# A change to a kernel

A Trainium2 kernel in raw Bass. Each change is traced through the code before it is run; then its result is given, and at the end why.

## The inputs

The reference program's inputs, by name, type and shape:

~~~text
dense_ctx: float32 [512, 16]
ids: int32 [512, 40]
tbl_0: float32 [1000, 64]
tbl_1: float32 [1000, 64]
tbl_2: float32 [1250, 64]
tbl_3: float32 [1000, 64]
tbl_4: float32 [1000, 64]
tbl_5: float32 [125000, 64]
tbl_6: float32 [12500, 64]
tbl_7: float32 [1000, 64]
tbl_8: float32 [12500, 64]
tbl_9: float32 [125000, 64]
tbl_10: float32 [125000, 64]
tbl_11: float32 [12500, 64]
tbl_12: float32 [1000, 64]
tbl_13: float32 [1000, 64]
tbl_14: float32 [1250, 64]
tbl_15: float32 [1250, 64]
tbl_16: float32 [12500, 64]
tbl_17: float32 [1000, 64]
tbl_18: float32 [12500, 64]
tbl_19: float32 [12500, 64]
tbl_20: float32 [1250, 64]
tbl_21: float32 [1000, 64]
tbl_22: float32 [1000, 64]
tbl_23: float32 [1000, 64]
tbl_24: float32 [12500, 64]
tbl_25: float32 [1250, 64]
tbl_26: float32 [1000, 64]
tbl_27: float32 [1250, 64]
tbl_28: float32 [1000, 64]
tbl_29: float32 [1000, 64]
tbl_30: float32 [1000, 64]
tbl_31: float32 [1000, 64]
tbl_32: float32 [1000, 64]
tbl_33: float32 [1000, 64]
tbl_34: float32 [1250, 64]
tbl_35: float32 [1250, 64]
tbl_36: float32 [1000, 64]
tbl_37: float32 [1000, 64]
tbl_38: float32 [12500, 64]
tbl_39: float32 [1000, 64]
W_top1: float32 [796, 512]
b_top1: float32 [512]
W_top2: float32 [512, 256]
b_top2: float32 [256]
W_top3: float32 [256, 1]
L0_rec_W: float32 [780, 64, 64]
~~~

## The kernel

This version passes the check below.

~~~python
from contextlib import ExitStack
import numpy as np
import concourse.bass as bass
from concourse import mybir
ALU = mybir.AluOpType
ACT = mybir.ActivationFunctionType
F32 = mybir.dt.float32
I32 = mybir.dt.int32
P = 128
B = 512
BT = B // P
F = 40
D = 64
NP = F // 2
N_DENSE = 16
N1, N2 = 512, 256
M1, M2 = N1 // P, N2 // P
ONE_HOT_PAIRS = (0, 2, 4, 6)
ONE_HOT_FIELDS = (0, 1, 3, 4, 7, 12, 13, 17)
TABLE_ROWS = 1000
TK = 8
KEPT = ((1, 3, 5, 7), (8, 9, 10, 11))
KEPT_PAIRS = KEPT[0] + KEPT[1]
ROWS_FROM = (8, 16)
ROW_PROD_SLOTS = (4, 2)
ROW_W_SLOTS = 2
ROW_SUMS = 16
ROW_EVERY = 2.0
CHUNK = 8
W_SLOTS = 4
Y_SLOTS = 3
G_UNITS = 8
ROW_SLOTS = 4
ROUND = 4
ROW_LAG = 2
BANK_ROUNDS = 8
SUM_LAG = 3
MIX_SLOTS = 2
LEAD = 5
EARLY_JOBS = {0: [("look", 0), ("look", 2), ("turn", 1)], 3: [("look", 4), ("turn", 3)], 11: [("turn", 5)],
              16: [("look", 6)]}
EARLY_PAIRS = 7
TK_STEP = 2
TK_STEPS = TK // TK_STEP
ROWS_AT = {0: [(n, i) for n in range(2) for i in range(TK_STEPS)] + [(2, 0), (2, 1)], 1: [(2, 2)], 2: [(2, 3)],
           4: [(3, 0)], 7: [(3, 1)], 10: [(3, 2)], 13: [(3, 3)]}
PARTIAL_PAIRS = 2
PARTIAL_EVERY = 4
SPACER = 128
PACED_FROM = 12
def plan_order():
    one_hot, others = list(ONE_HOT_FIELDS), [f for f in range(F) if f not in ONE_HOT_FIELDS]
    return [(one_hot if p // 2 in ONE_HOT_PAIRS else others).pop(0) for p in range(F)]
ORDER = plan_order()
GATHERED = [k for k in range(NP) if k not in ONE_HOT_PAIRS]
def plan_units():
    units = []
    for k in range(1, NP):
        own = [("cross", m, k) for m in range(k) if not any(k >= ROWS_FROM[q] and m in KEPT[q] for q in range(2))]
        if k % 4 == 3:
            own.insert(min(k, 6), ("inner", k // 4))
        units += own
    start = units.index(("cross", 0, ROWS_FROM[0]))
    behind = [[] for _ in units]
    for i in range(BT * (NP - ROWS_FROM[0])):
        k, bt = ROWS_FROM[0] + i // BT, i % BT
        behind[max(start + int(ROW_EVERY * i), units.index(("cross", 0, k)) + 2 * bt)].append(("rows", k, bt, 0))
    for k in range(ROWS_FROM[1], NP):
        for bt in range(BT):
            behind[units.index(("cross", 0, k)) + 2 * bt + 1].append(("rows", k, bt, 1))
    units = [u for unit, more in zip(units, behind) for u in [unit] + more]
    return units, {k: units.index(("cross", 0, k)) for k in range(1, NP)}
UNITS, FIRST = plan_units()
STEPS = len(UNITS)
SUMMED = [s for s, u in enumerate(UNITS) if u[0] != "rows"]
ROWED, ROWED_POOL = ([s for s, u in enumerate(UNITS) if u[0] == "rows" and u[3] == q] for q in range(2))
NUMBER = {s: n for units in (SUMMED, ROWED, ROWED_POOL) for n, s in enumerate(units)}
CHUNKS = -(-len(SUMMED) // CHUNK)
ROUNDS = -(-len(SUMMED) // ROUND)
EARLY_BANKS = 2 * PARTIAL_PAIRS
ROW_BANKS = (EARLY_BANKS - 1, EARLY_BANKS + 1)
BANKS = EARLY_BANKS + 3
ROW_GROUPS = NP - ROWS_FROM[0]
GROUPS_IN_BANK = P // ROW_SUMS
LAST_UNITS = len(SUMMED) - ROUND * (ROUNDS - 1)
DENSE_ROW = 16
Z_TURN_AT = ROWED[BT * GROUPS_IN_BANK - 1] + 8
assert STEPS == 195 and ROUNDS == EARLY_BANKS * BANK_ROUNDS + 1 and LAST_UNITS == ROUND - 1
assert ROW_SUMS * (NP - ROWS_FROM[0] + NP - ROWS_FROM[1]) == 2 * P
INNER_AT = {u[1]: s for s, u in enumerate(UNITS) if u[0] == "inner"}
def pairs_of(s):
    unit = UNITS[s]
    if unit[0] == "cross":
        _, m, k = unit
        return [(h, h, hh, 2 * m + h, 2 * k + hh) for h in range(2) for hh in range(2)]
    a = 4 * unit[1]
    return [(n % 2, n // 2, n % 2 ^ n // 2, 2 * (a + n) + n % 2, 2 * (a + n) + 1 - n % 2) for n in range(4)]
def w_columns(s, bank, half):
    at = bank if UNITS[s][0] == "inner" else half
    return slice(D * at, D * at + D)
def bank_of_round(r):
    return (0, 1, 2, EARLY_BANKS, BANKS - 1)[r // BANK_ROUNDS]
def z_row(s, bank, half):
    r, u = divmod(NUMBER[s], ROUND)
    return bank_of_round(r), 32 * u + 4 * (r % BANK_ROUNDS) + 2 * bank + half
def row_pairs(k, q):
    return [(h, 2 * n + hh, 2 * k + h, 2 * m + hh) for h in range(2) for n, m in enumerate(KEPT[q]) for hh in range(2)]
def row_sum(k, q, h, n):
    return ROW_SUMS * (k - ROWS_FROM[q] + ROW_GROUPS * q) + ROW_SUMS // 2 * h + n
ROW_UNITS = [(k, q) for q in range(2) for k in range(ROWS_FROM[q], NP)]
def plan_jobs():
    jobs_at = [[] for _ in range(STEPS)]
    for at, jobs in EARLY_JOBS.items():
        jobs_at[at] += jobs
    for k in range(EARLY_PAIRS, NP):
        jobs_at[FIRST[k] - LEAD].append(("turn", k))
    for q, s in INNER_AT.items():
        jobs_at[max(FIRST[4 * q + 3], s - 6)].append(("mix", q))
    for pair in range(PARTIAL_PAIRS):
        at = SUMMED[ROUND * BANK_ROUNDS * (2 + pair) - 1] + SUM_LAG + 3
        if pair == 1:
            at = max(at, Z_TURN_AT + 4)
        for m in range(M1):
            while any(job[0] == "turn" for jobs in jobs_at[at - PARTIAL_EVERY + 1:at + PARTIAL_EVERY] for job in jobs):
                at += 1
            jobs_at[at].append(("partial", pair, m))
            at += PARTIAL_EVERY
    jobs_at[Z_TURN_AT].append(("z_turn", 0))
    jobs_at[STEPS - 2].append(("z_turn", 1))
    return jobs_at
JOBS_AT = plan_jobs()
JOBS = [job for at in JOBS_AT for job in at]
TURNS = [job for job in JOBS if job[0] != "mix"]
TURN_SEQ = {job: n for n, job in enumerate(TURNS)}
EARLY_TURNS = sum(job[0] != "mix" for job in JOBS_AT[0])
TURN_BANK = [2 * Y_SLOTS - n if n < EARLY_TURNS else 2 * Y_SLOTS for n in range(len(TURNS))]
ON_DVE = [job[0] == "partial" and job[1] > 0 for job in TURNS]
LOOKS = [job[1] for job in TURNS if job[0] == "look"]
def plan_row_groups():
    at = []
    for k, q in ROW_UNITS:
        j, units = k - ROWS_FROM[q], (ROWED, ROWED_POOL)[q]
        free = units[BT * (j - ROW_W_SLOTS + 1) - 1] if j >= ROW_W_SLOTS else FIRST[EARLY_PAIRS - 1 if q == 0 else ROWS_FROM[1] - 2]
        at.append(max(c for c in range(CHUNKS) if c < W_SLOTS or SUMMED[CHUNK * (c - W_SLOTS + 1) - 1] <= free))
    return at
ROW_GROUP_AT = plan_row_groups()
assert LOOKS == list(ONE_HOT_PAIRS)
def round_at(s):
    last = s - SUM_LAG
    if last >= 0 and UNITS[last][0] != "rows" and NUMBER[last] % ROUND == ROUND - 1:
        return NUMBER[last] // ROUND
    return None
def last_of_round(r):
    return SUMMED[min(ROUND * r + ROUND, len(SUMMED)) - 1]
def dlrm_tower(nc, ids, ids_one_hot, row_numbers, small_tables, tables, dense_t, w_units, w_rows, w1, b1, w2, b2, w3, out):
    ctx = ExitStack()
    with ctx:
        def sb(name, shape, dt=F32):
            return ctx.enter_context(nc.sbuf_tensor(name, shape, dt))
        def ps(name, shape):
            return ctx.enter_context(nc.psum_tensor(name, shape, F32))
        def sem(name):
            return ctx.enter_context(nc.semaphore(name))
        ids_sb = sb("ids_sb", [P, BT, F], I32)
        ident = sb("ident", [P, P])
        selector = sb("selector", [P, 62])
        rows = sb("rows", [P, ROW_SLOTS, BT, 2 * D])
        kept = sb("kept", [P, 2, BT, 4, 2 * D])
        x = sb("x", [P, NP, B])
        numbers = sb("numbers", [P, TK])
        w_sb = sb("w_sb", [P, W_SLOTS, CHUNK * P])
        prod = sb("prod", [P, 2 * G_UNITS, B])
        z_sb = sb("z_sb", [P, BANKS, B])
        w3_sb = sb("w3_sb", [P, M2])
        b1_sb = sb("b1_sb", [P, M1])
        b2_sb = sb("b2_sb", [P, M2])
        x_mix = sb("x_mix", [P, MIX_SLOTS, 2, B])
        spacer = sb("spacer", [P, SPACER])
        with nc.sbuf_tensor("one_hot", [P, 2, TK, B], F32) as one_hot, \
                nc.sbuf_tensor("table", [P, len(LOOKS), 2, TK, D], F32) as table:
            pass
        row_prod = [sb("row_prod", [P, ROW_PROD_SLOTS[0], 2, B]), sb("row_prod_pool", [P, ROW_PROD_SLOTS[1], 2, B])]
        w_rows_sb = sb("w_rows_sb", [P, 2, ROW_W_SLOTS, B])
        z_rows = sb("z_rows", [P, BT, 2 * P])
        w1_sb = sb("w1_sb", [P, BANKS, N1])
        w2_sb = sb("w2_sb", [P, M1, N2])
        partial_sb = sb("partial_sb", [P, M1 - 1, B])
        partial = [partial_sb[:, m, :] for m in range(M1 - 1)] + [z_sb[:, 0, :]]
        ids_all = x[:, NP - 2 * len(LOOKS):NP, :].bitcast(I32)
        h1_sb = prod[:, 0:M1, :]
        h2_sb = prod[:, M1:M1 + M2, :]
        y_sb = prod[0:1, M1 + M2, :]
        y_ps = ps("y_ps", [P, Y_SLOTS, 2, B])
        z_ps = ps("z_ps", [P, B])
        t_ps = ps("t_ps", [P, B])[:]
        def turn_ps(n):
            bank = TURN_BANK[n]
            return t_ps if bank == 2 * Y_SLOTS else y_ps[:, bank // 2, bank % 2, :]
        h1_ps = [y_ps[:, m // 2, m % 2, :] for m in range(M1)]
        h2_ps = [y_ps[:, 2, m, :] for m in range(M2)]
        out_ps = t_ps[0:1, :]
        ids_loaded = sem("ids_loaded")
        gathered = [sem(f"gathered{s}") for s in range(len(KEPT_PAIRS) + ROW_SLOTS)]
        w_rows_loaded = [[sem(f"w_rows_loaded{q}_{s}") for s in range(ROW_W_SLOTS)] for q in range(2)]
        w_loaded = [sem(f"w_loaded{s}") for s in range(W_SLOTS)]
        table_loaded = [sem(f"table_loaded{n}") for n in range(len(LOOKS))]
        looked_loaded = [sem(f"looked_loaded{n}") for n in range(len(LOOKS))]
        numbers_loaded = sem("numbers_loaded")
        w1_loaded = sem("w1_loaded")
        mlp_loaded = sem("mlp_loaded")
        dense_loaded = sem("dense_loaded")
        ident_zeroed = sem("ident_zeroed")
        ident_ready = sem("ident_ready")
        spaced = sem("spaced")
        selector_zeroed = sem("selector_zeroed")
        selector_ready = sem("selector_ready")
        z_zeroed = sem("z_zeroed")
        one_hot_made = sem("one_hot_made")
        one_hot_used = sem("one_hot_used")
        turned = sem("turned")
        turn_on_act = sem("turn_on_act")
        turn_on_dve = sem("turn_on_dve")
        mixed = sem("mixed")
        y_ready = sem("y_ready")
        prod_ready = sem("prod_ready")
        round_summed = sem("round_summed")
        rows_summed = sem("rows_summed")
        rows_halved = sem("rows_halved")
        rows_by_pool = sem("rows_by_pool")
        z_saved = sem("z_saved")
        h1_summed = sem("h1_summed")
        h1_added = sem("h1_added")
        h1_ready = sem("h1_ready")
        h2_summed = sem("h2_summed")
        h2_ready = sem("h2_ready")
        out_summed = sem("out_summed")
        out_ready = sem("out_ready")
        out_stored = sem("out_stored")
        def rows_of(n):
            kept_pairs = len(KEPT_PAIRS)
            if n < kept_pairs:
                return n, 1
            return kept_pairs + (n - kept_pairs) % ROW_SLOTS, (n - kept_pairs) // ROW_SLOTS + 1
        def rows_ap(n, bt):
            place, _ = rows_of(n)
            if n < len(KEPT_PAIRS):
                return kept[:, place // 4, bt, place % 4, :]
            return rows[:, place - len(KEPT_PAIRS), bt, :]
        def wait_turn_done(eng, n):
            if ON_DVE[n]:
                eng.wait_ge(turn_on_dve, sum(ON_DVE[:n + 1]))
            else:
                eng.wait_ge(turn_on_act, n + 1 - sum(ON_DVE[:n + 1]))
        def wait_x(eng, k):
            wait_turn_done(eng, TURN_SEQ["look" if k in ONE_HOT_PAIRS else "turn", k])
        block = ctx.enter_context(nc.Block())
        @block.sync
        def _(sp):
            def load_weights(c):
                if c >= W_SLOTS:
                    sp.wait_ge(y_ready, SUMMED[CHUNK * (c - W_SLOTS + 1) - 1] + 1)
                sp.dma_start(w_sb[:, c % W_SLOTS, :], w_units[c]).then_inc(w_loaded[c % W_SLOTS], 16)
            def load_row_weights(n):
                k, q = ROW_UNITS[n]
                j, units = k - ROWS_FROM[q], (ROWED, ROWED_POOL)[q]
                if j >= ROW_W_SLOTS:
                    sp.wait_ge(y_ready, units[BT * (j - ROW_W_SLOTS + 1) - 1] + 1)
                else:
                    sp.wait_ge(turned, TURN_SEQ["look", LOOKS[-1]] + 1)
                sp.dma_start(w_rows_sb[:, q, j % ROW_W_SLOTS, :],
                             w_rows[n]).then_inc(w_rows_loaded[q][j % ROW_W_SLOTS], 16)
            def load_ids(n):
                for h in range(2):
                    sp.dma_start(ids_all[:, 2 * n + h, :], ids_one_hot[2 * n + h:2 * n + h + 1, :].to_broadcast([P, B])
                                 ).then_inc(looked_loaded[n], 16)
            def load_tables(n):
                for h in range(2):
                    sp.dma_start(table[:, n, h, :, :], small_tables[2 * n + h]).then_inc(table_loaded[n], 16)
            sp.dma_start(numbers[:], row_numbers).then_inc(numbers_loaded, 16)
            load_ids(0)
            sp.dma_start(ids_sb[:], ids.rearrange("(t p) f -> p t f", p=P)).then_inc(ids_loaded, 16)
            load_tables(0)
            load_ids(1)
            load_tables(1)
            load_weights(0)
            for n in range(2, len(LOOKS)):
                load_ids(n)
                load_tables(n)
            for c in range(1, CHUNKS):
                load_weights(c)
                for n in range(len(ROW_UNITS)):
                    if ROW_GROUP_AT[n] == c:
                        load_row_weights(n)
                if c == 5:
                    sp.wait_ge(z_zeroed, 1)
                    sp.dma_start(z_sb[DENSE_ROW:DENSE_ROW + N_DENSE, BANKS - 1, :],
                                 dense_t).then_inc(dense_loaded, 16)
                if c == 9:
                    sp.dma_start(w1_sb[:], w1).then_inc(w1_loaded, 16)
                if c == 11:
                    sp.dma_start(w2_sb[:], w2).then_inc(mlp_loaded, 16)
                    sp.dma_start(w3_sb[:], w3).then_inc(mlp_loaded, 16)
                    sp.dma_start(b1_sb[:], b1).then_inc(mlp_loaded, 16)
                    sp.dma_start(b2_sb[:], b2).then_inc(mlp_loaded, 16)
            sp.wait_ge(out_ready, 1)
            sp.dma_start(out.rearrange("b o -> o b"), y_sb).then_inc(out_stored, 16)
            sp.wait_ge(out_stored, 16)
        @block.gpsimd
        def _(pool):
            pool.memset(ident[:], 0.0).then_inc(ident_zeroed, 1)
            pool.wait_ge(ident_zeroed, 1)
            pool.affine_select(out=ident[:], in_=ident[:], compare_op=ALU.not_equal, fill=1.0, base=0,
                               pattern=[[-1, P]], channel_multiplier=1).then_inc(ident_ready, 1)
            def sum_rows(s):
                _, k, bt, q = UNITS[s]
                n, first = NUMBER[s], row_sum(k, q, 0, 0)
                prods = row_prod[1][:, n % ROW_PROD_SLOTS[1]].rearrange("p h (n e) -> p (h n) e", e=D)
                pool.wait_ge(prod_ready, s + 1)
                for level in range(5):
                    half = D >> level + 1
                    pool.tensor_tensor(prods[:, :, 0:half], prods[:, :, 0:half], prods[:, :, half:2 * half],
                                       ALU.add).then_inc(rows_halved, 1)
                    pool.wait_ge(rows_halved, 5 * n + level + 1)
                pool.tensor_tensor(z_rows[:, bt, first:first + ROW_SUMS], prods[:, :, 0], prods[:, :, 1],
                                   ALU.add).then_inc(rows_by_pool, 1)
            pool.wait_ge(ids_loaded, 16)
            summed = 0
            for n, k in enumerate(GATHERED):
                place, use = rows_of(n)
                if use > 1:
                    pool.wait_ge(turned, TURN_SEQ["turn", GATHERED[n - ROW_SLOTS]] + 1)
                for i in range(2 * BT):
                    h, bt = divmod(i, BT)
                    f = ORDER[2 * k + h]
                    if (at := 2 * BT * n + i) > 0:
                        pool.memset(spacer[:], 0.0).then_inc(spaced, 1)
                        pool.wait_ge(spaced, at)
                    if k >= PACED_FROM:
                        pace = FIRST[k - 2] + i * (FIRST[k - 1] - FIRST[k - 2]) // (2 * BT)
                        while summed < len(ROWED_POOL) and ROWED_POOL[summed] + 3 <= pace:
                            sum_rows(ROWED_POOL[summed])
                            summed += 1
                        pool.wait_ge(y_ready, pace)
                    pool.indirect_dma_start(
                        rows_ap(n, bt)[:, h * D:(h + 1) * D], None, tables[f],
                        bass.IndirectOffsetOnAxis(ap=ids_sb[:, bt, f:f + 1], axis=0),
                    ).then_inc(gathered[place], 16)
            for s in ROWED_POOL[summed:]:
                sum_rows(s)
        @block.scalar
        def _(act):
            def copy_turn(job):
                n = TURN_SEQ[job]
                if job[0] == "partial" and job[1]:
                    return
                act.wait_ge(turned, n + 1)
                if job[0] in ("look", "turn"):
                    act.activation(x[:, job[1], :], turn_ps(n), ACT.Copy).then_inc(turn_on_act, 1)
                elif job[0] == "z_turn":
                    act.activation(z_sb[:, ROW_BANKS[job[1]], :], turn_ps(n), ACT.Copy).then_inc(turn_on_act, 1)
                else:
                    act.activation(partial[job[2]], turn_ps(n), ACT.Copy).then_inc(turn_on_act, 1)
            def mix(q):
                if q >= MIX_SLOTS:
                    act.wait_ge(prod_ready, INNER_AT[q - MIX_SLOTS] + 1)
                for n in range(4):
                    k, into, other = 4 * q + n, D * (n % 2 ^ n // 2), D * (1 - n % 2)
                    wait_x(act, k)
                    act.activation(x_mix[into:into + D, q % MIX_SLOTS, n // 2, :], x[other:other + D, k, :],
                                   ACT.Copy).then_inc(mixed, 1)
            def save_bank(r):
                act.wait_ge(round_summed, r + 1)
                act.activation(z_sb[:, bank_of_round(r), :], z_ps[:], ACT.Copy).then_inc(z_saved, 1)
            def sum_rows(s):
                _, k, bt, q = UNITS[s]
                act.wait_ge(prod_ready, s + 1)
                for h in range(2):
                    for n in range(ROW_SUMS // 2):
                        own = row_prod[0][:, NUMBER[s] % ROW_PROD_SLOTS[0], h, D * n:D * n + D]
                        column = row_sum(k, q, h, n)
                        ins = act.activation(own, own, ACT.Copy, accum_out=z_rows[:, bt, column:column + 1])
                ins.then_inc(rows_summed, 1)
            for s in range(STEPS):
                for job in JOBS_AT[s]:
                    if job[0] == "mix":
                        mix(job[1])
                    else:
                        copy_turn(job)
                if (r := round_at(s)) is not None and r % BANK_ROUNDS == BANK_ROUNDS - 1:
                    save_bank(r)
                if s - ROW_LAG in ROWED:
                    sum_rows(s - ROW_LAG)
            save_bank(ROUNDS - 1)
            act.wait_ge(mlp_loaded, 64)
            for m in range(M1):
                act.wait_ge(h1_added, m + 1)
                act.activation(h1_sb[:, m, :], partial[m], ACT.Relu, bias=b1_sb[:, m:m + 1]).then_inc(h1_ready, 1)
            for m in range(M2):
                act.wait_ge(h2_summed, m + 1)
                act.activation(h2_sb[:, m, :], h2_ps[m], ACT.Relu, bias=b2_sb[:, m:m + 1]).then_inc(h2_ready, 1)
            act.wait_ge(out_summed, 1)
            act.activation(y_sb, out_ps, ACT.Copy).then_inc(out_ready, 1)
        @block.vector
        def _(dve):
            dve.memset(selector[:], 0.0).then_inc(selector_zeroed, 1)
            dve.memset(z_sb[:, BANKS - 1, :], 0.0).then_inc(z_zeroed, 1)
            dve.wait_ge(selector_zeroed, 1)
            for n in range(2):
                dve.memset(selector[D * n:D * n + D, 30 + n:31 + n], 1.0).then_inc(selector_ready, 1)
            def make_rows(n, step):
                if n == 0 and step == 0:
                    dve.wait_ge(numbers_loaded, 16)
                if step == 0:
                    dve.wait_ge(looked_loaded[n], 32)
                if n > 0 and step < TK_STEPS - 1:
                    dve.wait_ge(one_hot_used, (TK_STEPS - 1) * (n - 1) + step + 1)
                elif n > 0:
                    dve.wait_ge(turned, TURN_SEQ["look", LOOKS[n - 1]] + 1)
                for k in range(TK_STEP * step, TK_STEP * step + TK_STEP):
                    for h in range(2):
                        ins = dve.tensor_scalar(one_hot[:, h, k, :], ids_all[:, 2 * n + h, :],
                                                numbers[:, k:k + 1], None, ALU.is_equal)
                ins.then_inc(one_hot_made, 1)
            def add_partial(job):
                n = TURN_SEQ[job]
                dve.wait_ge(turned, n + 1)
                dve.tensor_tensor(partial[job[2]], turn_ps(n), partial[job[2]], ALU.add).then_inc(turn_on_dve, 1)
            def multiply(s):
                unit, n = UNITS[s], NUMBER[s]
                if unit[0] == "rows":
                    q = unit[3]
                    if n >= ROW_PROD_SLOTS[q]:
                        dve.wait_ge((rows_summed, rows_by_pool)[q], n - ROW_PROD_SLOTS[q] + 1)
                    if n == 0:
                        for place in range(4 * q, 4 * q + 4):
                            dve.wait_ge(gathered[place], 16 * 2 * BT)
                    leaf = kept[:, q, unit[2]:unit[2] + 1, :, :].rearrange("p o n d -> p o (n d)")
                    dve.wait_ge(y_ready, s + 1)
                    dve.tensor_tensor(row_prod[q][:, n % ROW_PROD_SLOTS[q]], y_ps[:, s % Y_SLOTS],
                                      leaf.to_broadcast([P, 2, B]), ALU.mult).then_inc(prod_ready, 1)
                    return
                if n >= G_UNITS:
                    dve.wait_ge(round_summed, (n - G_UNITS) // ROUND + 1)
                if unit[0] == "cross":
                    if unit[1] == 0:
                        wait_x(dve, unit[2])
                    leaf = x[:, unit[2]:unit[2] + 1, :].to_broadcast([P, 2, B])
                else:
                    dve.wait_ge(mixed, 4 * unit[1] + 4)
                    leaf = x_mix[:, unit[1] % MIX_SLOTS, :, :]
                at = 2 * (n % G_UNITS)
                dve.wait_ge(y_ready, s + 1)
                dve.tensor_tensor(prod[:, at:at + 2, :], y_ps[:, s % Y_SLOTS], leaf, ALU.mult).then_inc(prod_ready, 1)
            for s in range(STEPS):
                for n, step in ROWS_AT.get(s, ()):
                    make_rows(n, step)
                for job in JOBS_AT[s]:
                    if job[0] == "partial" and job[1]:
                        add_partial(job)
                multiply(s)
            for m in range(M1):
                dve.wait_ge(h1_summed, m + 1)
                dve.tensor_tensor(partial[m], h1_ps[m], partial[m], ALU.add).then_inc(h1_added, 1)
        @block.tensor
        def _(pe):
            def look_up(pair, dst):
                n = LOOKS.index(pair)
                pe.wait_ge(table_loaded[n], 32)
                for k in range(TK):
                    if k % TK_STEP == 0:
                        pe.wait_ge(one_hot_made, TK_STEPS * n + k // TK_STEP + 1)
                    for h in range(2):
                        ins = pe.matmul(dst[D * h:D * h + D, :], table[:, n, h, k, :], one_hot[:, h, k, :],
                                        start=(k == 0), stop=(k == TK - 1))
                    if k == TK - 1:
                        ins.then_inc(turned, 1)
                    elif k % TK_STEP == TK_STEP - 1:
                        ins.then_inc(one_hot_used, 1)
            def turn(job):
                n = TURN_SEQ[job]
                dst = turn_ps(n)
                if TURN_BANK[n] in TURN_BANK[:n]:
                    wait_turn_done(pe, max(i for i in range(n) if TURN_BANK[i] == TURN_BANK[n]))
                if job[0] == "look":
                    look_up(job[1], dst)
                elif job[0] == "turn":
                    at = GATHERED.index(job[1])
                    place, use = rows_of(at)
                    pe.wait_ge(gathered[place], 16 * 2 * BT * use)
                    for bt in range(BT):
                        ins = pe.transpose(dst[:, P * bt:P * bt + P], rows_ap(at, bt), ident[:])
                    ins.then_inc(turned, 1)
                elif job[0] == "z_turn":
                    own = slice(P * job[1], P * job[1] + P)
                    pe.wait_ge(rows_summed, BT * (ROW_GROUPS if job[1] else GROUPS_IN_BANK))
                    if job[1]:
                        pe.wait_ge(rows_by_pool, len(ROWED_POOL))
                    for bt in range(BT):
                        ins = pe.transpose(dst[:, P * bt:P * bt + P], z_rows[:, bt, own], ident[:])
                    ins.then_inc(turned, 1)
                else:
                    _, pair, m = job
                    if m == 0:
                        if pair == 0:
                            pe.wait_ge(w1_loaded, 16)
                        pe.wait_ge(z_saved, 2 + pair)
                        if pair == 1:
                            wait_turn_done(pe, TURN_SEQ["z_turn", 0])
                    for b in (2 * pair, 2 * pair + 1):
                        ins = pe.matmul(dst, w1_sb[:, b, P * m:P * m + P], z_sb[:, b, :],
                                        start=(b % 2 == 0), stop=(b % 2 == 1))
                    ins.then_inc(turned, 1)
            def multiply(s):
                unit, c = UNITS[s], NUMBER[s] // CHUNK
                if unit[0] == "rows":
                    if unit[2] == 0:
                        j, q = unit[1] - ROWS_FROM[unit[3]], unit[3]
                        pe.wait_ge(w_rows_loaded[q][j % ROW_W_SLOTS], 16 * (j // ROW_W_SLOTS + 1))
                elif NUMBER[s] % CHUNK == 0:
                    pe.wait_ge(w_loaded[c % W_SLOTS], 16 * (c // W_SLOTS + 1))
                if s >= Y_SLOTS:
                    pe.wait_ge(prod_ready, s - Y_SLOTS + 1)
                elif any(bank // 2 == s for bank in TURN_BANK[:EARLY_TURNS]):
                    wait_turn_done(pe, max(n for n in range(EARLY_TURNS) if TURN_BANK[n] // 2 == s))
                at, slot = P * (NUMBER[s] % CHUNK), s % Y_SLOTS
                low, high = slice(0, D), slice(D, P)
                if unit[0] == "rows":
                    _, k, bt, q = unit
                    for h, own in enumerate((low, high)):
                        ins = pe.matmul(y_ps[:, slot, h, :], x[own, k, P * bt:P * bt + P],
                                        w_rows_sb[own, q, (k - ROWS_FROM[q]) % ROW_W_SLOTS, :], start=True, stop=True)
                    ins.then_inc(y_ready, 1)
                    return
                if unit[0] == "cross":
                    _, m, k = unit
                    if m == 0:
                        wait_x(pe, k)
                    if k == 1:
                        wait_x(pe, 0)
                    for h, own in enumerate((low, high)):
                        ins = pe.matmul(y_ps[:, slot, h, :], w_sb[own, c % W_SLOTS, at:at + P], x[own, m, :],
                                        start=True, stop=True)
                    ins.then_inc(y_ready, 1)
                    return
                for bank in range(2):
                    for h, own in enumerate((low, high)):
                        ins = pe.matmul(y_ps[(low, high)[h ^ bank], slot, bank, :],
                                        w_sb[own, c % W_SLOTS, at + D * bank:at + D * bank + D],
                                        x[own, 4 * unit[1] + 2 * bank + h, :], start=True, stop=True)
                ins.then_inc(y_ready, 1)
            def sum_round(r):
                units = range(ROUND * r, min(ROUND * r + ROUND, len(SUMMED)))
                pe.wait_ge(prod_ready, last_of_round(r) + 1)
                if r == 0:
                    pe.wait_ge(selector_ready, 2)
                elif r % BANK_ROUNDS == 0:
                    pe.wait_ge(z_saved, r // BANK_ROUNDS)
                row = 4 * (r % BANK_ROUNDS)
                for n in range(2):
                    for u in units:
                        last = n == 1 and (r % BANK_ROUNDS == BANK_ROUNDS - 1 or u + ROUND >= len(SUMMED))
                        q = 32 * (u % ROUND)
                        ins = pe.matmul(z_ps[q:q + 32, :], selector[:, 30 - row - 2 * n:62 - row - 2 * n],
                                        prod[:, 2 * (u % G_UNITS) + n, :],
                                        start=(n == 0 and row == 0), stop=last)
                if r == ROUNDS - 1:
                    pe.wait_ge(dense_loaded, 16)
                    ins = pe.matmul(z_ps[32 * LAST_UNITS:32 * LAST_UNITS + 32, :], ident[:, 0:32], z_sb[:, BANKS - 1, :],
                                    start=True, stop=True)
                ins.then_inc(round_summed, 1)
            def first_layer(b, m):
                if m == 0 and b == ROW_BANKS[1]:
                    wait_turn_done(pe, TURN_SEQ["z_turn", 1])
                elif m == 0:
                    pe.wait_ge(z_saved, 4 if b == EARLY_BANKS else 5)
                return pe.matmul(h1_ps[m], w1_sb[:, b, P * m:P * m + P], z_sb[:, b, :],
                                 start=(b == EARLY_BANKS), stop=(b == BANKS - 1))
            pe.wait_ge(ident_ready, 1)
            for s in range(STEPS):
                for job in JOBS_AT[s]:
                    if job[0] != "mix":
                        turn(job)
                multiply(s)
                if (r := round_at(s)) is not None:
                    sum_round(r)
            for r in range(ROUNDS - 1):
                if last_of_round(r) + SUM_LAG >= STEPS:
                    sum_round(r)
            assert STEPS % Y_SLOTS == 0
            pe.wait_ge(prod_ready, STEPS - 2)
            for m in range(2):
                first_layer(EARLY_BANKS, m)
            sum_round(ROUNDS - 1)
            pe.wait_ge(prod_ready, STEPS)
            for b in range(EARLY_BANKS, BANKS):
                for m in range(2 if b == EARLY_BANKS else 0, M1):
                    ins = first_layer(b, m)
                    if b == BANKS - 1:
                        ins.then_inc(h1_summed, 1)
            pe.wait_ge(mlp_loaded, 64)
            for k in range(M1):
                pe.wait_ge(h1_ready, k + 1)
                for m in range(M2):
                    ins = pe.matmul(h2_ps[m], w2_sb[:, k, P * m:P * m + P], h1_sb[:, k, :],
                                    start=(k == 0), stop=(k == M1 - 1))
                    if k == M1 - 1:
                        ins.then_inc(h2_summed, 1)
            for k in range(M2):
                pe.wait_ge(h2_ready, k + 1)
                ins = pe.matmul(out_ps, w3_sb[:, k:k + 1], h2_sb[:, k, :], start=(k == 0), stop=(k == M2 - 1))
            ins.then_inc(out_summed, 1)
def pair_numbers():
    return {p: n for n, p in enumerate(zip(*np.triu_indices(F, k=1)))}
def lay_out_units(w):
    number = pair_numbers()
    laid = np.zeros((CHUNKS, P, CHUNK, P), w.dtype)
    for s in SUMMED:
        c, at = divmod(NUMBER[s], CHUNK)
        for rows, bank, half, i, j in pairs_of(s):
            i, j = ORDER[i], ORDER[j]
            m = w[number[(i, j)]] if i < j else w[number[(j, i)]].T
            laid[c, D * rows:D * rows + D, at, w_columns(s, bank, half)] = m
    return laid.reshape(CHUNKS, P, CHUNK * P)
def lay_out_rows(w):
    number = pair_numbers()
    laid = np.zeros((len(ROW_UNITS), P, B), w.dtype)
    for at, (k, q) in enumerate(ROW_UNITS):
        for h, n, i, j in row_pairs(k, q):
            i, j = ORDER[i], ORDER[j]
            laid[at, D * h:D * h + D, D * n:D * n + D] = w[number[(i, j)]] if i < j else w[number[(j, i)]].T
    return laid
def lay_out_top1(w):
    number = pair_numbers()
    laid = np.zeros((P, BANKS, N1), w.dtype)
    for s in SUMMED:
        for _, bank, half, i, j in pairs_of(s):
            z_bank, row = z_row(s, bank, half)
            i, j = ORDER[i], ORDER[j]
            laid[row, z_bank] = w[number[(min(i, j), max(i, j))]]
    for k, q in ROW_UNITS:
        for h, n, i, j in row_pairs(k, q):
            z_bank, row = divmod(row_sum(k, q, h, n), P)
            i, j = ORDER[i], ORDER[j]
            laid[row, ROW_BANKS[z_bank]] = w[number[(min(i, j), max(i, j))]]
    dense_row = 32 * LAST_UNITS + DENSE_ROW
    laid[dense_row:dense_row + N_DENSE, BANKS - 1] = w[len(number):]
    return laid
def lay_out_table(t):
    laid = np.zeros((P * TK, D), t.dtype)
    laid[:TABLE_ROWS] = t
    return laid.reshape(P, TK, D)
def kernel(**inputs):
    import concourse.bacc as _bacc
    from concourse.bass_utils import run_bass_kernel_spmd as _run
    a = {name: np.ascontiguousarray(x) for name, x in inputs.items()}
    gathered = [f for f in range(F) if f not in ONE_HOT_FIELDS]
    arrays = {
        "in_ids": a["ids"],
        "in_ids_one_hot": np.ascontiguousarray(a["ids"][:, ONE_HOT_FIELDS].T),
        "in_row_numbers": np.arange(P * TK, dtype=np.float32).reshape(P, TK),
        "in_small_tables": np.stack([lay_out_table(a[f"tbl_{f}"]) for f in ONE_HOT_FIELDS]),
        **{f"in_tbl_{f}": a[f"tbl_{f}"] for f in gathered},
        "in_dense_t": np.ascontiguousarray(a["dense_ctx"].T),
        "in_w_units": lay_out_units(a["L0_rec_W"]),
        "in_w_rows": lay_out_rows(a["L0_rec_W"]),
        "in_w1": lay_out_top1(a["W_top1"]),
        "in_b1": np.ascontiguousarray(a["b_top1"].reshape(M1, P).T),
        "in_w2": np.ascontiguousarray(a["W_top2"].reshape(M1, P, N2).transpose(1, 0, 2)),
        "in_b2": np.ascontiguousarray(a["b_top2"].reshape(M2, P).T),
        "in_w3": np.ascontiguousarray(a["W_top3"].reshape(M2, P).T),
    }
    nc = _bacc.Bacc("TRN2", target_bir_lowering=False, num_devices=1)
    ap = {name: nc.dram_tensor(name, x.shape, mybir.dt.from_np(x.dtype), kind="ExternalInput").ap()
          for name, x in arrays.items()}
    out = nc.dram_tensor("out_y", (B, 1), F32, kind="ExternalOutput").ap()
    dlrm_tower(nc, ap["in_ids"], ap["in_ids_one_hot"], ap["in_row_numbers"], ap["in_small_tables"],
               {f: ap[f"in_tbl_{f}"] for f in gathered}, ap["in_dense_t"], ap["in_w_units"], ap["in_w_rows"],
               ap["in_w1"], ap["in_b1"], ap["in_w2"], ap["in_b2"], ap["in_w3"], out)
    r = _run(nc, [arrays], core_ids=[0])
    return r.results[0]["out_y"]
~~~

## The check

Each version is built for the chip and then run in the instruction-level simulator with its race detector on. The run must end, and the outputs must be finite and agree with the reference within bounds. A version can fail by a data race, a semaphore race, a deadlock, NaN or inf, wrong values, a read of memory that it has not written, or a refusal by the build. The simulator fills memory that was never written with NaN and refuses most reads of bytes that still belong to an earlier tile.

## Change 1, to the kernel above

~~~diff
--- before.py
+++ after.py
@@ -21,11 +21,11 @@
 TK = 8
 KEPT = ((1, 3, 5, 7), (8, 9, 10, 11))
 KEPT_PAIRS = KEPT[0] + KEPT[1]
-ROWS_FROM = (8, 16)
+ROWS_FROM = (9, 16)
 ROW_PROD_SLOTS = (4, 2)
 ROW_W_SLOTS = 2
 ROW_SUMS = 16
-ROW_EVERY = 2.0
+ROW_EVERY = (2.5, 1.8)
 CHUNK = 8
 W_SLOTS = 4
 Y_SLOTS = 3
@@ -61,10 +61,14 @@
             own.insert(min(k, 6), ("inner", k // 4))
         units += own
     start = units.index(("cross", 0, ROWS_FROM[0]))
+    before_pool = units.index(("cross", 0, ROWS_FROM[1])) - start
     behind = [[] for _ in units]
     for i in range(BT * (NP - ROWS_FROM[0])):
         k, bt = ROWS_FROM[0] + i // BT, i % BT
-        behind[max(start + int(ROW_EVERY * i), units.index(("cross", 0, k)) + 2 * bt)].append(("rows", k, bt, 0))
+        at = ROW_EVERY[0] * i
+        if at > before_pool:
+            at = before_pool + ROW_EVERY[1] * (i - before_pool / ROW_EVERY[0])
+        behind[max(start + int(at), units.index(("cross", 0, k)) + 2 * bt)].append(("rows", k, bt, 0))
     for k in range(ROWS_FROM[1], NP):
         for bt in range(BT):
             behind[units.index(("cross", 0, k)) + 2 * bt + 1].append(("rows", k, bt, 1))
@@ -85,8 +89,9 @@
 LAST_UNITS = len(SUMMED) - ROUND * (ROUNDS - 1)
 DENSE_ROW = 16
 Z_TURN_AT = ROWED[BT * GROUPS_IN_BANK - 1] + 8
-assert STEPS == 195 and ROUNDS == EARLY_BANKS * BANK_ROUNDS + 1 and LAST_UNITS == ROUND - 1
-assert ROW_SUMS * (NP - ROWS_FROM[0] + NP - ROWS_FROM[1]) == 2 * P
+assert STEPS == 195 and ROUNDS == EARLY_BANKS * BANK_ROUNDS + 2 and LAST_UNITS == ROUND - 1
+ROW_COLUMNS = ROW_SUMS * (NP - ROWS_FROM[0] + NP - ROWS_FROM[1])
+assert P < ROW_COLUMNS <= 2 * P
 INNER_AT = {u[1]: s for s, u in enumerate(UNITS) if u[0] == "inner"}
 def pairs_of(s):
     unit = UNITS[s]
@@ -109,7 +114,7 @@
     return ROW_SUMS * (k - ROWS_FROM[q] + ROW_GROUPS * q) + ROW_SUMS // 2 * h + n
 ROW_UNITS = [(k, q) for q in range(2) for k in range(ROWS_FROM[q], NP)]
 def plan_jobs():
-    jobs_at = [[] for _ in range(STEPS)]
+    jobs_at = [[] for _ in range(STEPS + 1)]
     for at, jobs in EARLY_JOBS.items():
         jobs_at[at] += jobs
     for k in range(EARLY_PAIRS, NP):
@@ -126,7 +131,7 @@
             jobs_at[at].append(("partial", pair, m))
             at += PARTIAL_EVERY
     jobs_at[Z_TURN_AT].append(("z_turn", 0))
-    jobs_at[STEPS - 2].append(("z_turn", 1))
+    jobs_at[STEPS].append(("z_turn", 1))
     return jobs_at
 JOBS_AT = plan_jobs()
 JOBS = [job for at in JOBS_AT for job in at]
@@ -137,12 +142,15 @@
 ON_DVE = [job[0] == "partial" and job[1] > 0 for job in TURNS]
 LOOKS = [job[1] for job in TURNS if job[0] == "look"]
 def plan_row_groups():
-    at = []
-    for k, q in ROW_UNITS:
+    groups = []
+    for n, (k, q) in enumerate(ROW_UNITS):
         j, units = k - ROWS_FROM[q], (ROWED, ROWED_POOL)[q]
-        free = units[BT * (j - ROW_W_SLOTS + 1) - 1] if j >= ROW_W_SLOTS else FIRST[EARLY_PAIRS - 1 if q == 0 else ROWS_FROM[1] - 2]
-        at.append(max(c for c in range(CHUNKS) if c < W_SLOTS or SUMMED[CHUNK * (c - W_SLOTS + 1) - 1] <= free))
-    return at
+        free = FIRST[EARLY_PAIRS - 1 if q == 0 else ROWS_FROM[1] - 2]
+        if j >= ROW_W_SLOTS:
+            free = units[BT * (j - ROW_W_SLOTS + 1) - 1]
+        c = max(c for c in range(CHUNKS) if c < W_SLOTS or SUMMED[CHUNK * (c - W_SLOTS + 1) - 1] <= free)
+        groups.append((free, n, c))
+    return [(n, c) for _, n, c in sorted(groups)]
 ROW_GROUP_AT = plan_row_groups()
 assert LOOKS == list(ONE_HOT_PAIRS)
 def round_at(s):
@@ -181,7 +189,7 @@
             pass
         row_prod = [sb("row_prod", [P, ROW_PROD_SLOTS[0], 2, B]), sb("row_prod_pool", [P, ROW_PROD_SLOTS[1], 2, B])]
         w_rows_sb = sb("w_rows_sb", [P, 2, ROW_W_SLOTS, B])
-        z_rows = sb("z_rows", [P, BT, 2 * P])
+        z_rows = sb("z_rows", [P, BT, ROW_COLUMNS])
         w1_sb = sb("w1_sb", [P, BANKS, N1])
         w2_sb = sb("w2_sb", [P, M1, N2])
         partial_sb = sb("partial_sb", [P, M1 - 1, B])
@@ -288,8 +296,8 @@
                 load_tables(n)
             for c in range(1, CHUNKS):
                 load_weights(c)
-                for n in range(len(ROW_UNITS)):
-                    if ROW_GROUP_AT[n] == c:
+                for n, behind in ROW_GROUP_AT:
+                    if behind == c:
                         load_row_weights(n)
                 if c == 5:
                     sp.wait_ge(z_zeroed, 1)
@@ -357,7 +365,8 @@
                 if job[0] in ("look", "turn"):
                     act.activation(x[:, job[1], :], turn_ps(n), ACT.Copy).then_inc(turn_on_act, 1)
                 elif job[0] == "z_turn":
-                    act.activation(z_sb[:, ROW_BANKS[job[1]], :], turn_ps(n), ACT.Copy).then_inc(turn_on_act, 1)
+                    own = slice(0, ROW_COLUMNS - P if job[1] else P)
+                    act.activation(z_sb[own, ROW_BANKS[job[1]], :], turn_ps(n)[own, :], ACT.Copy).then_inc(turn_on_act, 1)
                 else:
                     act.activation(partial[job[2]], turn_ps(n), ACT.Copy).then_inc(turn_on_act, 1)
             def mix(q):
@@ -391,6 +400,7 @@
                 if s - ROW_LAG in ROWED:
                     sum_rows(s - ROW_LAG)
             save_bank(ROUNDS - 1)
+            copy_turn(JOBS_AT[STEPS][0])
             act.wait_ge(mlp_loaded, 64)
             for m in range(M1):
                 act.wait_ge(h1_added, m + 1)
@@ -491,12 +501,12 @@
                         ins = pe.transpose(dst[:, P * bt:P * bt + P], rows_ap(at, bt), ident[:])
                     ins.then_inc(turned, 1)
                 elif job[0] == "z_turn":
-                    own = slice(P * job[1], P * job[1] + P)
+                    own = slice(P * job[1], min(P * job[1] + P, ROW_COLUMNS))
                     pe.wait_ge(rows_summed, BT * (ROW_GROUPS if job[1] else GROUPS_IN_BANK))
                     if job[1]:
                         pe.wait_ge(rows_by_pool, len(ROWED_POOL))
                     for bt in range(BT):
-                        ins = pe.transpose(dst[:, P * bt:P * bt + P], z_rows[:, bt, own], ident[:])
+                        ins = pe.transpose(dst[0:own.stop - own.start, P * bt:P * bt + P], z_rows[:, bt, own], ident[:])
                     ins.then_inc(turned, 1)
                 else:
                     _, pair, m = job
@@ -558,7 +568,7 @@
                 row = 4 * (r % BANK_ROUNDS)
                 for n in range(2):
                     for u in units:
-                        last = n == 1 and (r % BANK_ROUNDS == BANK_ROUNDS - 1 or u + ROUND >= len(SUMMED))
+                        last = n == 1 and (r % BANK_ROUNDS == BANK_ROUNDS - 1 or r == ROUNDS - 1)
                         q = 32 * (u % ROUND)
                         ins = pe.matmul(z_ps[q:q + 32, :], selector[:, 30 - row - 2 * n:62 - row - 2 * n],
                                         prod[:, 2 * (u % G_UNITS) + n, :],
@@ -566,15 +576,16 @@
                 if r == ROUNDS - 1:
                     pe.wait_ge(dense_loaded, 16)
                     ins = pe.matmul(z_ps[32 * LAST_UNITS:32 * LAST_UNITS + 32, :], ident[:, 0:32], z_sb[:, BANKS - 1, :],
-                                    start=True, stop=True)
+                                    start=False, stop=True)
                 ins.then_inc(round_summed, 1)
             def first_layer(b, m):
                 if m == 0 and b == ROW_BANKS[1]:
                     wait_turn_done(pe, TURN_SEQ["z_turn", 1])
                 elif m == 0:
                     pe.wait_ge(z_saved, 4 if b == EARLY_BANKS else 5)
-                return pe.matmul(h1_ps[m], w1_sb[:, b, P * m:P * m + P], z_sb[:, b, :],
-                                 start=(b == EARLY_BANKS), stop=(b == BANKS - 1))
+                own = slice(0, ROW_COLUMNS - P if b == ROW_BANKS[1] else P)
+                return pe.matmul(h1_ps[m], w1_sb[own, b, P * m:P * m + P], z_sb[own, b, :],
+                                 start=(b == EARLY_BANKS), stop=(b == ROW_BANKS[1]))
             pe.wait_ge(ident_ready, 1)
             for s in range(STEPS):
                 for job in JOBS_AT[s]:
@@ -592,10 +603,13 @@
                 first_layer(EARLY_BANKS, m)
             sum_round(ROUNDS - 1)
             pe.wait_ge(prod_ready, STEPS)
-            for b in range(EARLY_BANKS, BANKS):
-                for m in range(2 if b == EARLY_BANKS else 0, M1):
+            for m in range(2, M1):
+                first_layer(EARLY_BANKS, m)
+            turn(JOBS_AT[STEPS][0])
+            for b in (BANKS - 1, ROW_BANKS[1]):
+                for m in range(M1):
                     ins = first_layer(b, m)
-                    if b == BANKS - 1:
+                    if b == ROW_BANKS[1]:
                         ins.then_inc(h1_summed, 1)
             pe.wait_ge(mlp_loaded, 64)
             for k in range(M1):
~~~

### Trace

1. The diff, hunk by hunk.
 - `ROWS_FROM` (8,16)→(9,16); `ROW_EVERY` becomes a pair. These feed `UNITS` and every table derived from it.
 - `plan_units`: a two-rate placement of q=0 row units.
 - Asserts: ROUNDS is now 34; `ROW_COLUMNS` is new.
 - `plan_jobs`: one extra list, with `("z_turn",1)` at index STEPS.
 - `plan_row_groups`: sorted (n, c) pairs, used by the SP queue and semaphores `w_rows_loaded`.
 - `z_rows` shrinks to [P, BT, ROW_COLUMNS].
 - ACT z_turn copy: partitions `own`; a `copy_turn` after `save_bank(ROUNDS - 1)`.
 - PE z_turn: narrower transposes into `t_ps`.
 - `sum_round`: the `last` condition, and dense matmul `start=False` on `z_ps`.
 - `first_layer`: partition slice, stop on bank 5; tail loops reordered (`h1_ps`, `h1_summed`).

2. Counts. Cross units: 190 − 11·4 − 4·4 = 130, plus 5 inner = 135 summed. Rows: 44 + 16 = 60. STEPS = 195 and 195 % 3 = 0. ROUNDS = ceil(135/4) = 34 = 4·8+2; LAST_UNITS = 135−132 = 3. ROW_COLUMNS = 16·15 = 240. CHUNKS = 17. All asserts hold.

3. Placement. Unit index of cross(0,9) is 36+2 = 38; the k=9..15 sizes 5,6,8,8,9,10,12 sum to 58, so `before_pool` = 58 and cross(0,16) is at 96. Then 17:104, 18:113, 19:123, end 135. Does any index run past 134? For i=43: 58+1.8·(43−23.2) = 93.6, index 131. For i=0: 38. For i=28: 58+8.64 = 66.6, index 104, after 96. The last pool row is behind 130. Every row follows its cross(0,k), which does `wait_x(pe, k)`, so x[k] is ready. The last q=0 row is step 191; ACT sums it at 193, inside its loop.

4. Rounds. Unit 131 is step 131+59 = 190, so `round_at(193)` gives r=32 in the loop. Unit 127 is step 182, so round 31 is summed at 185 and ACT saves it at 185. Round 32 has r%8=0 and waits `z_saved` 4, which that save gives (r=7,15,23,31). Unit 134 is step 194 and 134%4=2, so round 33 is left for the tail. The catch-up loop tests 190+3 ≥ 195: false, so round 32 is not summed twice. DVE n=132 waits (124)//4+1 = 32 rounds; slot 4 belonged to n=124 in round 31. Unit 132 is step 192, past PE step 185, so no cycle.

5. Does the last bank keep round 32's quadrant 3? Round 32 has units u=0..3, row=0, and `start` true for n=0, writing all 32 rows of each quadrant. Round 33 uses row=4, start false, quadrants 0..2. The dense matmul writes quadrant 96..127, where round 32 left sums in 96..99. With `start=False` it adds: ident[:,0:32] selects z_sb rows 0..31, of which 0..15 are zero from the memset and 16..31 are dense. The Trainium skill's PSUM page says a matmul without `first_mm` adds where the bit is set; round 32 set those columns. Rows 96..99 gain zero, and 112..127 hold dense over zeros. `dense_row` = 112 matches. `stop` for quadrants 0..2 comes in r=33, for quadrant 3 with dense. Closed.

6. z_rows columns. q=0 groups k=9..16 fill 0..127, k=17..19 fill 128..175; q=1 fills 16·11=176..239. z_turn 0 waits `rows_summed` 32, exactly eight groups. ROWED[31] is step 110+1+31+7 = 149, so Z_TURN_AT = 157. ACT sums step 149 at its step 151, ahead. z_turn 1 waits 44 and 16, both reachable totals. Its source is 128×112, the identity is 128×128, the output is `dst[0:112, ...]` per 128 columns: shapes agree. ACT reads `turn_ps(n)[0:112, :]`, all written, and fills z_sb[0:112, 5]. `first_layer(5,m)` reads 112 partitions of both operands, so no unwritten row is touched. `lay_out_top1` puts columns 128..239 at rows 0..111 of bank 5.

7. Jobs. Partial pair 1: SUMMED[95] is step 118, +6 = 124, raised to 161. Turns 18 and 19 sit at 149 and 169. Partials land at 161, 165, then 169 moves to 173, then 177. Pair 0 starts at 73+6 = 79, where turn gaps are at least 11, so the search ends. z_turn 0 at 157 fills bank 3 before 161, and PE waits for its copy. Pair 1 needs `z_saved` 3, given for round 23 at step 121.

8. SP queue: can sorting make a wait sit ahead of a load it depends on? Chunk c waits for SUMMED[8(c−3)−1]; a group behind c has `free` at or above that, and below the next chunk's value. Sorted by `free`, the y_ready waits never go down, and each load's user comes after its own wait. First groups: free = FIRST[6] = 16; SUMMED[15]=15 fits, so c=5; they wait for look 6, which PE turns at step 16. PE needs chunk 6 only at n=48. Within each q, j ascends, so `w_rows_loaded` waits 16·(j//2+1) meet the intended loads. Slot j%2 is freed by group j−2's last y_ready. Closed.

9. Pool pacing. `row_prod` for q=1 has two slots; DVE at pool row n waits `rows_by_pool` n−1. If DVE sticks at step S_n, PE can bring y_ready to S_n+3. Pool blocked on a pace p has summed every row with S+3 ≤ p; being stuck needs p > S_n+3 while S_(n−2)+3 > p, which is impossible. Gather 19 is paced below FIRST[18]=154, before turn 19 at 169. The drain loop sums the remainder.

10. Aliasing. one_hot takes 32768 bytes; row_prod, its pool twin and w_rows_sb take 16384+8192+8192 = 32768. z_rows (3840) and w1_sb (14336) then reach 50944; table ends at 49152. z_rows is written only after row products, long past look 6; the w1 load at c=9 follows SP's wait on that look. w2_sb starts beyond the table. No new overlap.

11. Tail on PE. prod_ready 193 frees slot 0, for `h1_ps[0..1]`. `sum_round(33)` waits prod_ready 195 and dense_loaded, then signals 34. m=2,3 of bank 4 follow, writing slot 1, already consumed. Then z_turn 1: its t_ps predecessor is partial (1,3), a DVE read, covered by `wait_turn_done`. ACT is at `save_bank(33)` (round_summed 34), then `copy_turn` (turned). PE's b=6 waits z_saved 5, given by that save; b=5 waits for ACT's copy. ACT needs nothing later from PE, so no cycle. Each h1 group starts at 4, continues at 6, stops at 5, and only b=5 increments `h1_summed`. Four groups occupy four banks.

12. Reuse afterwards. ACT writes h1 into prod slots only after round_summed 34 and h1_added. `out_ps` in t_ps follows ACT's z_turn copy, waited by PE. The dense read of z_sb bank 6 precedes the save over it through round_summed. Does k=8 lose pairs? It now has cross units with 1,3,5,7, and `row_pairs` starts at 9: each pair once.

13. Weighing. No fault was met. The riskiest new access is the dense matmul accumulating into quadrant 3; it closes on round 32's `start=(n == 0 and row == 0)` over all four quadrants. Next is the late z_turn, closed by `wait_turn_done(pe, TURN_SEQ["z_turn", 1])` with ACT's `copy_turn` queued after the save. The forecast is a pass.

Verdict before the run: it passes the check (chance of passing: 91 in 100).

### Result

The version passed the check. It also gave the right result on a Trainium2 chip.

## Why change 1 passed

A near version deadlocked:

~~~text
DeadlockException: Deadlock detected!
simulate(): machine quiescent with 31 timeline(s) still parked — deadlock:
  core 0 I-132: parked on SemWait { wait: SyncWait { sync_type: semaphore, id: 145, ant_name: Some("y_ready"), wait_mode: sem_ge_imm, wait_value: Some(164), wait_reg: None }, receive_overhead_ns: 0 }
  core 0 I-1715: parked on SemWait { wait: SyncWait { sync_type: semaphore, id: 146, ant_name: Some("prod_ready"), wait_mode: sem_ge_imm, wait_value: Some(160), wait_reg: None }, receive_overhead_ns: 8 }
[cut]
~~~

From that version to this one (the hunks that bear on the fault; 6 others are left out):

~~~diff
--- before.py
+++ after.py
@@ -143,10 +143,13 @@
 LOOKS = [job[1] for job in TURNS if job[0] == "look"]
 def plan_row_groups():
-    at = []
-    for k, q in ROW_UNITS:
+    groups = []
+    for n, (k, q) in enumerate(ROW_UNITS):
         j, units = k - ROWS_FROM[q], (ROWED, ROWED_POOL)[q]
-        free = units[BT * (j - ROW_W_SLOTS + 1) - 1] if j >= ROW_W_SLOTS else FIRST[EARLY_PAIRS - 1 if q == 0 else ROWS_FROM[1] - 2]
-        at.append(max(c for c in range(CHUNKS) if c < W_SLOTS or SUMMED[CHUNK * (c - W_SLOTS + 1) - 1] <= free))
-    return at
+        free = FIRST[EARLY_PAIRS - 1 if q == 0 else ROWS_FROM[1] - 2]
+        if j >= ROW_W_SLOTS:
+            free = units[BT * (j - ROW_W_SLOTS + 1) - 1]
+        c = max(c for c in range(CHUNKS) if c < W_SLOTS or SUMMED[CHUNK * (c - W_SLOTS + 1) - 1] <= free)
+        groups.append((free, n, c))
+    return [(n, c) for _, n, c in sorted(groups)]
 ROW_GROUP_AT = plan_row_groups()
 assert LOOKS == list(ONE_HOT_PAIRS)
@@ -294,6 +297,6 @@
             for c in range(1, CHUNKS):
                 load_weights(c)
-                for n in range(len(ROW_UNITS)):
-                    if ROW_GROUP_AT[n] == c:
+                for n, behind in ROW_GROUP_AT:
+                    if behind == c:
                         load_row_weights(n)
                 if c == 5:
~~~

The riskiest place is the SP queue. It takes its waits in program order, and chunk 16's loads are followed by four row groups. Recounted, their waits are `y_ready` 136 (k=18, q=1), 150 (k=18, q=0), 153 (k=19, q=1) and 164 (k=19, q=0). `return [(n, c) for _, n, c in sorted(groups)]` issues them in that order.

The near version looped over n, so both q=0 groups came first. SP parked on 164, which `ROWED[35]` = 163 explains. PE's step 157, the first k=18 pool unit, needs `w_rows_loaded` from the group queued behind that wait, so `y_ready` never reaches 164. I-132 is thus likely SP. I-1715, on `prod_ready` 160, is likely ACT's `sum_rows(159)`. The rule comes from the code; the message supplies the values.

In the original kernel the row that k=19, q=0 waits for lies behind base unit 108, ahead of the first k=18 pool row behind 110. Here those are 117 and 114.

A second cycle, not run separately, would stand in this schedule had `jobs_at[STEPS - 2]` been kept. ACT would wait there for `z_turn` 1 at step 193 before summing row step 191, while PE waits for `rows_summed` 44. Index STEPS and the late `copy_turn` remove it.

The trace in hindsight. The forecast was right. Step 8 decided it: sorting by `free` keeps SP's waits from going down, and "each load's user comes after its own wait" holds on recount (136 against use at 157, 150 against 167, 153 against 177, 164 against 180). Step 11 closed the moved `z_turn`, and step 5 the accumulating dense matmul. Step 8 gave no late numbers for the users. The pass settles, for the simulator, the doubts on queue order, pool pacing and the tail; the separate chip run gave the right result.

To carry over. When a schedule change shifts the rates of two streams whose loads share one in-order queue, list that queue's waits by value and check that none stands ahead of a load needed to reach it.
